# A change to a kernel

A Trainium2 kernel in Tile for eight cores. Each change is traced through the code before it is run; then its result is given, and at the end why.

## The inputs

From the reference program:

~~~python
kernel_name = 'mk_seq_preln_d1_jaxref_r8_403096'
~~~

The reference program's inputs, by name, type and shape, before any split over the cores:

~~~text
L0_attn_inputs: bfloat16 [8, 1024, 128]
L0_attn_ln_gamma: bfloat16 [128]
L0_attn_ln_beta: bfloat16 [128]
L0_attn_Wq: bfloat16 [16, 16]
L0_attn_bq: bfloat16 [16]
L0_attn_Wk: bfloat16 [16, 16]
L0_attn_bk: bfloat16 [16]
L0_attn_Wv: bfloat16 [16, 16]
L0_attn_bv: bfloat16 [16]
L0_attn_Wp: bfloat16 [16, 16]
L0_attn_u_bias: bfloat16 [8, 16]
L0_attn_v_bias: bfloat16 [8, 16]
L0_attn_Wo: bfloat16 [128, 128]
L0_attn_bo: bfloat16 [128]
L0_ffn_Wr1: bfloat16 [128, 64]
L0_ffn_br1: bfloat16 [64]
L0_ffn_ln_scale: bfloat16 [64]
L0_ffn_ln_bias: bfloat16 [64]
L0_ffn_Wr2: bfloat16 [64, 8]
L0_ffn_br2: bfloat16 [8]
L0_ffn_W1: bfloat16 [8, 128, 1024]
L0_ffn_b1: bfloat16 [8, 1024]
L0_ffn_W2: bfloat16 [8, 512, 128]
L0_ffn_b2: bfloat16 [8, 128]
~~~

## The kernel

This version passes the check below.

~~~python
import math
import numpy as np
import concourse.bass as bass
import concourse.tile as tile
from concourse import mybir
BF = mybir.dt.bfloat16
F32 = mybir.dt.float32
AF = mybir.ActivationFunctionType
OP = mybir.AluOpType
AX = mybir.AxisListType
S, E, H, DH, NT = 1024, 128, 8, 16, 8
NEX, FF = 8, 512
ISC = 1.0 / math.sqrt(128.0)
NPRE = 0
BOUND2 = 64.0 * 75.0 * 75.0
def input_shard_spec():
    return {"L0_attn_inputs": (("core_a", "core_b", "hbm"), None, None)}
def _consts():
    import ml_dtypes
    bf = ml_dtypes.bfloat16
    p = np.arange(128)
    h, c = p // 16, p % 16
    ident = np.eye(128)
    bd = (h[:, None] == h[None, :]).astype(float)
    P0 = np.zeros((128, 2, 128))
    P1 = np.zeros((128, 2, 128))
    P2 = np.zeros((128, 2, 128))
    for i in range(128):
        g, hl = divmod(h[i], 4)
        P0[i, g, 32 * hl + c[i]] = 1
        P1[i, g, 32 * hl + 16 + c[i]] = 1
        if c[i] % 2 == 1:
            P2[i, g, 32 * hl + 16 + c[i] - 1] = -1
        else:
            P2[i, g, 32 * hl + 16 + c[i] + 1] = 1
    selE = np.zeros((128, 4))
    for r in range(128):
        if r % 32 < 16:
            selE[r, r // 32] = 1
    emask = np.ones((128, 64))
    emask[127, 56:64] = 0
    sel8 = np.zeros((128, 8))
    sel8[p, h] = 1
    rep = np.zeros((128, 128))
    rep[c, p] = 1
    small = np.concatenate(
        [ident, bd, rep, P1.reshape(128, 256), P2.reshape(128, 256),
         -P2.reshape(128, 256), P0.reshape(128, 256), selE, emask, sel8], axis=1)
    offs = {}
    o = 0
    for n, w in [("ident", 128), ("bd", 128), ("rep", 128), ("P1", 256), ("P2", 256), ("P2n", 256), ("P0", 256),
                 ("selE", 4), ("emask", 64), ("sel8", 8)]:
        offs[n] = (o, w)
        o += w
    div = np.exp(np.arange(0, E, 2, dtype=np.float32) * np.float32(-math.log(10000.0) / E)).astype(np.float64)
    w = div[p // 2]
    n = np.arange(1026)
    C = np.cos(w[:, None] * n)
    Sn = np.sin(w[:, None] * n)
    PE = np.where((p % 2 == 0)[:, None], Sn, C)[:, :1024]
    trig = np.stack([C[:, 1023::-1], Sn[:, 1023::-1], C[:, 1:1025], Sn[:, 1:1025], PE])
    return small.astype(bf), offs, trig.astype(bf), ident.astype(np.float32)
def kernel(tc, ins, outs):
    nc = tc.nc
    out = outs[0][:, :, :]
    I = {k.replace("L0_attn_", "a_").replace("L0_ffn_", "f_"): v[(slice(None),) * len(v.shape)] for k, v in ins.items()}
    V, A, G, T, SY = nc.vector, nc.scalar, nc.gpsimd, nc.tensor, nc.sync
    small_np, offs, trig_np, id32_np = _consts()
    small_d = nc.inline_tensor(small_np, name="csmall")
    trig_d = nc.inline_tensor(trig_np, name="ctrig")
    id32_d = nc.inline_tensor(id32_np, name="cid32")
    from contextlib import ExitStack
    with ExitStack() as ctx:
        pool = ctx.enter_context(tc.sbuf_pool(name="pers", bufs=1))
        ps = ctx.enter_context(tc.psum_pool(name="ps", bufs=1))
        def sc(shape, dt=F32):
            return ps.tile(shape, dt, name="sc", tag="sc", bufs=3)
        def acc(shape, dt=F32):
            return ps.tile(shape, dt, name="acc", tag="acc", bufs=1)
        def cxt(shape, dt=F32):
            return ps.tile(shape, dt, name="cx", tag="cx", bufs=1)
        def t_(shape, dt, name):
            return pool.tile(shape, dt, name=name, tag=name)
        work = ctx.enter_context(tc.sbuf_pool(name="work", bufs=1))
        manual = ExitStack()
        manual.enter_context(tc.manual_schedule())
        x_sb = t_([128, NT, E], BF, "x_sb")
        xv = I["a_inputs"][0].rearrange("(h p t) e -> h p t e", h=2, p=128)
        cs = t_([128, small_np.shape[1]], BF, "cs")
        ws = t_([16, 4, 16], BF, "ws")
        rows = t_([6, 128], BF, "rows")
        eps = t_([128, 4], F32, "eps")
        G.memset(eps[:, 0:1], 1e-10)
        G.memset(eps[:, 1:2], 1.0)
        for hf in range(2):
            SY.dma_start(out=x_sb[:, 4 * hf:4 * hf + 4], in_=xv[hf])
        for i, k in ((3, "Wp"), (0, "Wq"), (1, "Wk"), (2, "Wv")):
            G.dma_start(out=ws[:, i], in_=I["a_" + k][:, :])
        SY.dma_start(out=cs[:, 0:384], in_=small_d[:, 0:384])
        junk = t_([128, 8], F32, "junk")
        A.activation(out=junk[:, 0:1], in_=eps[:, 1:2], func=AF.Sqrt)
        for i, k in enumerate(["ln_gamma", "ln_beta"]):
            SY.dma_start(out=rows[i:i + 1, :], in_=I["a_" + k].unsqueeze(0))
        for i, k in enumerate(["bq", "bk"]):
            A.dma_start(out=rows[4 + i:5 + i, :].rearrange("o (h d) -> o h d", h=8), in_=I["a_" + k].unsqueeze(0).unsqueeze(0).broadcast_to([1, 8, 16]))
        for i, k in enumerate(["u_bias", "v_bias"]):
            SY.dma_start(out=rows[2 + i:3 + i, :], in_=I["a_" + k].rearrange("h d -> (h d)").unsqueeze(0))
        trigs = [work.tile([128, 1024], BF, name="trig%d" % i, tag="gg", bufs=4) for i in range(4)] + [t_([128, 1024], BF, "trig4")]
        SY.dma_start(out=trigs[2][:], in_=trig_d[2])
        SY.dma_start(out=trigs[3][:], in_=trig_d[3])
        SY.dma_start(out=cs[:, 384:], in_=small_d[:, 384:])
        for i in (4, 0, 1):
            SY.dma_start(out=trigs[i][:], in_=trig_d[i])
        def con(n):
            o, w = offs[n]
            return cs[:, o:o + w]
        bvb = t_([128, 16], BF, "bvb")
        SY.dma_start(out=bvb[:], in_=I["a_bv"].partition_broadcast(128))
        bob = t_([128, 128], BF, "bob")
        SY.dma_start(out=bob[:], in_=I["a_bo"].partition_broadcast(128))
        big = pool.tile([128, 16384], BF, name="w1r", tag="big", bufs=1)
        w1 = big[:, 0:8192].rearrange("p (e f) -> p e f", e=NEX)
        SY.dma_start(out=w1, in_=I["f_W1"].rearrange("e d f -> d e f"))
        w1c = big[:, 8192:16384].rearrange("p (e f) -> p e f", e=NEX)
        SY.dma_start(out=w1c, in_=I["f_W1"][:, 0, :].partition_broadcast(128))
        wo = t_([128, 128], BF, "wo")
        SY.dma_start(out=wo[:], in_=I["a_Wo"][:, :])
        id32 = t_([128, 128], F32, "id32")
        SY.dma_start(out=id32[:], in_=id32_d[:, :])
        rb = t_([128, 64], BF, "rb")
        SY.dma_start(out=rb[:], in_=I["f_br1"].partition_broadcast(128))
        lncb = t_([128, 2], BF, "lncb")
        for i, k in enumerate(["ln_scale", "ln_bias"]):
            SY.dma_start(out=lncb[:, i:i + 1], in_=I["f_" + k].unsqueeze(1).unsqueeze(0).broadcast_to([2, 64, 1]))
        br2b = t_([128, 8], BF, "br2b")
        SY.dma_start(out=br2b[:], in_=I["f_br2"].partition_broadcast(128))
        wr1 = t_([128, 64], BF, "wr1")
        SY.dma_start(out=wr1[:], in_=I["f_Wr1"][:, :])
        wr2b = t_([128, 8], BF, "wr2b")
        for i in range(2):
            SY.dma_start(out=wr2b[64 * i:64 * i + 64, :], in_=I["f_Wr2"][:, :])
        b2s = t_([8, 128], BF, "b2s")
        SY.dma_start(out=b2s[:], in_=I["f_b2"][:, :])
        w2 = t_([128, NEX, 4, 128], BF, "w2")
        SY.dma_start(out=w2[:], in_=I["f_W2"].rearrange("e (c f) d -> f e c d", f=128))
        ident = con("ident")
        bd3 = con("bd").rearrange("p (h d) -> p h d", h=8)
        st0 = t_([128, NT, 6], F32, "st0")
        mv0 = t_([128, NT, 2], F32, "mv0")
        r0 = t_([128, NT], F32, "r0")
        nb0 = t_([128, NT], F32, "nb0")
        z = work.tile([128, 2048], BF, name="zq", tag="gT", bufs=3)[:, 0:1024].rearrange("p (t e) -> p t e", t=NT)
        xnT = t_([128, 1032], BF, "xnT")
        colf = t_([128, 8], F32, "colf")
        colb = t_([128, 3], BF, "colb")
        wbd = t_([128, 4, 8, 16], BF, "wbd")
        wpad = t_([128, 2, 8, 32], BF, "wpad")
        wrep = t_([128, 4, 16], BF, "wrep")
        wT = t_([128, 2, 128], BF, "wT")
        wqp = t_([128, 128], BF, "wqp")
        a = t_([128, 1032], BF, "a")
        tCA, tSA, tCB, tSB = [work.tile([128, 1032], BF, name=n, tag=n, bufs=1) for n in ("tCA", "tSA", "tCB", "tSB")]
        QA = t_([128, 2, 1024], BF, "QA")
        QB = t_([128, 2, 1024], BF, "QB")
        K = t_([128, 2, 1032], BF, "K")
        pbias = t_([128, 2, 2], F32, "pbias")
        Vt = t_([128, NT, 8, 32], BF, "Vt")
        Vs = t_([128, NT, 8, 16], BF, "Vs")
        Vd = pool.tile([128, 2, NT, 8, 32], BF, name="Vd", tag="wbc1", bufs=1)
        G.memset(wpad[:], 0.0)
        G.memset(xnT[:, 1024:1032], 0.0)
        G.memset(a[:, 1024:1032], 0.0)
        G.memset(tCB[:, 1024:1032], 0.0)
        G.memset(tSB[:, 1024:1032], 0.0)
        G.memset(K[:, :, 1024:1032], 0.0)
        G.memset(Vt[:, 0:3], 0.0)
        def ln_stats(src, t0, t1, st, mv):
            for t in range(t0, t1):
                V.bn_stats(out=st[:, t, :], in_=src[:, t, :])
            for t in range(t0, t1):
                V.bn_aggr(out=mv[:, t, :], in_=st[:, t, :])
        wr_ps = acc([128, 64])
        T.matmul(wr_ps[:], lhsT=con("rep")[0:16, :], rhs=ws[:].rearrange("p w d -> p (w d)"), start=True, stop=True)
        rw_ps = sc([128, 6], BF)
        T.transpose(rw_ps[:], rows[:], ident[0:6, 0:6])
        def sqrt_r0(hf):
            ts = slice(4 * hf, 4 * hf + 4)
            A.activation(out=r0[:, ts], in_=mv0[:, ts, 1], func=AF.Sqrt, scale=1.0 + 1e-5, bias=eps[:, 0:1])
        def scale_z(hf):
            ts = slice(4 * hf, 4 * hf + 4)
            V.reciprocal(out=r0[:, ts], in_=r0[:, ts])
            V.scalar_tensor_tensor(out=nb0[:, ts], in0=mv0[:, ts, 0], scalar=-1.0, in1=r0[:, ts], op0=OP.mult, op1=OP.mult)
            for t in range(4 * hf + 3, 4 * hf + 4):
                A.activation(out=z[:, t], in_=x_sb[:, t], func=AF.Identity, scale=r0[:, t:t + 1], bias=nb0[:, t:t + 1])
            for t in range(4 * hf, 4 * hf + 3):
                V.tensor_scalar(out=z[:, t], in0=x_sb[:, t], scalar1=mv0[:, t, 0:1], scalar2=r0[:, t:t + 1], op0=OP.subtract, op1=OP.mult)
        def trans_z(hf):
            zp = sc([128, 4, 128], BF)
            for t in range(4):
                T.transpose(zp[:, t], z[:, 4 * hf + t], ident)
            dst = xnT[:, 512 * hf:512 * hf + 512].rearrange("e (p t) -> e t p", t=4)
            if hf == 0:
                A.activation(out=dst, in_=zp[:], func=AF.Identity, scale=colf[:, 0:1], bias=colf[:, 1:2])
            else:
                V.tensor_scalar(out=dst, in0=zp[:], scalar1=colf[:, 0:1], scalar2=colf[:, 1:2], op0=OP.mult, op1=OP.add)
        ln_stats(x_sb, 0, 4, st0, mv0)
        sqrt_r0(0)
        ln_stats(x_sb, 4, 8, st0, mv0)
        A.activation(out=wrep[:], in_=wr_ps[:].rearrange("p (w d) -> p w d", w=4), func=AF.Copy)
        sqrt_r0(1)
        for dst, i in ((wbd[:, 3], 3), (wbd[:, 0], 0), (wpad[:, 0, :, 0:16], 0), (wpad[:, 1, :, 0:16], 1), (wbd[:, 2], 2)):
            G.tensor_tensor(out=dst, in0=bd3, in1=wrep[:, i, :].unsqueeze(1).broadcast_to([128, 8, 16]), op=OP.mult)
        G.memset(Vt[:, 3:8], 0.0)
        G.memset(Vd[64:128, 0], 0.0)
        G.memset(Vd[0:64, 1], 0.0)
        G.memset(Vt[:, :, :, 16:17], 1.0)
        scale_z(0)
        scale_z(1)
        V.tensor_copy(out=colf[:, 0:6], in_=rw_ps[:])
        V.tensor_tensor(out=colb[:, 2:3], in0=colf[:, 4:5], in1=colf[:, 3:4], op=OP.add)
        V.tensor_tensor(out=colb[:, 0:1], in0=colf[:, 4:5], in1=colf[:, 2:3], op=OP.add)
        V.tensor_copy(out=colb[:, 1:2], in_=colf[:, 5:6])
        wT_ps = sc([128, 2, 128], BF)
        for i in range(2):
            T.transpose(wT_ps[:, i], wbd[:, 3 - 3 * i].rearrange("p h d -> p (h d)"), ident)
        A.activation(out=wT[:], in_=wT_ps[:], func=AF.Copy)
        trans_z(0)
        wqp_ps = acc([128, 129])
        T.matmul(wqp_ps[:, 0:128], lhsT=wT[:, 1], rhs=wT[:, 0], start=True, stop=True, skip_group_check=True)
        T.matmul(wqp_ps[:, 128:129], lhsT=wT[:, 0], rhs=colb[:, 2:3], start=False, stop=True, skip_group_check=True)
        V.tensor_copy(out=wqp[:], in_=wqp_ps[:, 0:128])
        V.tensor_copy(out=colf[:, 7:8], in_=wqp_ps[:, 128:129])
        trans_z(1)
        H2 = [slice(0, 512), slice(512, 1024)]
        def P(n, g):
            return con(n)[:, 128 * g:128 * g + 128]
        def wg(i, g):
            return wpad[:, i, 4 * g:4 * g + 4].rearrange("p h d -> p (h d)")
        def projA(hf):
            ap_ = sc([128, 512])
            T.matmul(ap_[:], lhsT=wqp[:], rhs=xnT[:, H2[hf]], start=True, stop=True)
            A.activation(out=a[:, H2[hf]], in_=ap_[:], func=AF.Identity, bias=colf[:, 7:8])
        def mulB(sl):
            V.tensor_tensor(out=tCB[:, sl], in0=a[:, sl], in1=trigs[2][:, sl], op=OP.mult)
            V.tensor_tensor(out=tSB[:, sl], in0=a[:, sl], in1=trigs[3][:, sl], op=OP.mult)
        def mulA(hf):
            sl = H2[hf]
            G.tensor_tensor(out=tCA[:, sl], in0=a[:, sl], in1=trigs[0][:, sl], op=OP.mult)
            G.tensor_tensor(out=tSA[:, sl], in0=a[:, sl], in1=trigs[1][:, sl], op=OP.mult)
        def projK(g, hf, al=acc):
            sl = H2[hf]
            kp = al([128, 512])
            T.matmul(kp[:], lhsT=wg(1, g), rhs=xnT[:, sl], start=True, stop=False)
            T.matmul(kp[:], lhsT=P("P1", g), rhs=trigs[4][:, sl], start=False, stop=True)
            V.tensor_scalar(out=K[:, g, sl], in0=kp[:], scalar1=pbias[:, g, 1:2], scalar2=None, op0=OP.add)
        def projQ(g, A_, hf, al=acc):
            sl = H2[hf]
            qp = al([128, 512])
            rs = sl if A_ else slice(512 * hf + 1, 512 * hf + 513)
            T.matmul(qp[:], lhsT=wg(0, g), rhs=xnT[:, sl], start=True, stop=False)
            T.matmul(qp[:], lhsT=P("P1", g), rhs=(tCA if A_ else tCB)[:, rs], start=False, stop=False)
            T.matmul(qp[:], lhsT=P("P2" if A_ else "P2n", g), rhs=(tSA if A_ else tSB)[:, rs], start=False, stop=True)
            dst = (QA if A_ else QB)[:, g, sl]
            if al is acc:
                V.tensor_scalar(out=dst, in0=qp[:], scalar1=pbias[:, g, 0:1], scalar2=None, op0=OP.add)
            else:
                A.activation(out=dst, in_=qp[:], func=AF.Identity, bias=pbias[:, g, 0:1])
        projA(0)
        projA(1)
        A.activation(out=junk[:, 1:2], in_=a[:, 1023:1024], func=AF.Exp)
        mulA(0)
        pb_ps = acc([128, 2, 2])
        for g in range(2):
            T.matmul(pb_ps[:, g, :], lhsT=P("P0", g), rhs=colb[:, 0:2], start=(g == 0), stop=True, skip_group_check=True)
        mulB(H2[0])
        V.tensor_copy(out=pbias[:], in_=pb_ps[:])
        mulB(slice(512, 520))
        projK(0, 1, sc)
        projQ(0, False, 0, sc)
        projK(0, 0)
        mulA(1)
        wv = wbd[:, 2].rearrange("p h d -> p (h d)")
        bv4 = bvb[:].unsqueeze(1).broadcast_to([128, 32, 16])
        def copyV(hf):
            for h_ in range(2):
                r = slice(64 * h_, 64 * h_ + 64)
                V.tensor_copy(out=Vd[r, h_, 4 * hf:4 * hf + 4], in_=Vt[r, 4 * hf:4 * hf + 4])
        def projV(s, hfs=(0, 1)):
            for hf in hfs:
                vp = acc([128, 4, 128])
                for t in range(4):
                    if s == 0:
                        cl = xnT[:, 512 * hf + 128 * t:512 * hf + 128 * t + 128]
                    else:
                        cl = xnT[:, 512 * hf + t + 1:512 * hf + t + 510:4]
                    T.matmul(vp[:, t], lhsT=cl, rhs=wv, start=(t == 0), stop=True, skip_group_check=True)
                dst = Vt[:, 4 * hf:4 * hf + 4, :, 0:16] if s == 0 else Vs[:, 4 * hf:4 * hf + 4]
                V.tensor_tensor(out=dst.rearrange("p t h d -> p (t h) d"), in0=vp[:].rearrange("p t (h d) -> p (t h) d", h=8), in1=bv4, op=OP.add)
        prod = t_([128, 2, 1024], BF, "prod")
        zt = t_([128, 128], BF, "zt")
        G.memset(zt[:], 0.0)
        def keep_warm(cx, n):
            for _ in range(n):
                T.matmul(cx[:], lhsT=zt[:], rhs=cs[:, 0:512], start=False, stop=False, skip_group_check=True)
        Es = t_([128, NT, 8], F32, "Es")
        xbo = t_([128, NT, 128], F32, "xbo")
        x2 = t_([128, NT, 128], F32, "x2")
        sdp = {}
        def sd_prod(g):
            V.tensor_tensor(out=prod[:, g], in0=QA[:, g], in1=K[:, g, 1:1025], op=OP.mult)
        def sd_mm():
            ep = acc([128, NT, 8])
            sdp[0] = ep
            for t in range(NT):
                o = 512 * (t // 4) + t % 4
                for g in range(2):
                    T.matmul(ep[:, t, 4 * g:4 * g + 4], lhsT=prod[:, g, o:o + 509:4], rhs=con("selE"), start=(t == 0 and g == 0), stop=True, skip_group_check=True)
            A.activation(out=Es[:], in_=ep[:], func=AF.Exp, scale=ISC)
        def sd_mask():
            V.tensor_tensor(out=Es[:], in0=Es[:], in1=con("emask").rearrange("p (t h) -> p t h", t=NT), op=OP.mult)
        sqt = {}
        sqs = {}
        nrm = t_([128, 4], F32, "nrm")
        nr1 = t_([1, 4], F32, "nr1")
        flag = t_([1, 1], mybir.dt.int32, "flag")
        def bound_sq(i):
            src = [a[:, 0:1024], QA[:, 0], QA[:, 1], K[:, 0, 0:1024], K[:, 1, 0:1024]][i]
            if i // 2 not in sqt:
                sqt[i // 2] = work.tile([128, 2048], BF, name="sq", tag="gT", bufs=3)
            sqs[i] = sqt[i // 2][:, 1024 * (i % 2):1024 * (i % 2) + 1024]
            V.tensor_tensor(out=sqs[i], in0=src, in1=src, op=OP.mult)
        bps = {}
        def bound_mm():
            bp = acc([128, 3, 8, 8])
            for t in range(NT):
                for i in range(5):
                    o = ((i + 1) // 2, 4 * ((i + 1) % 2)) if i else (0, 0)
                    w = 4 if i else 8
                    T.matmul(bp[:, o[0], t, o[1]:o[1] + w], lhsT=sqs[i][:, 128 * t:128 * t + 128], rhs=con("selE") if i else con("sel8"),
                             start=(t == 0 and i == 0), stop=True, skip_group_check=True)
            V.tensor_reduce(out=nrm[:, 0:3], in_=bp[:].rearrange("p i t h -> p i (t h)"), op=OP.max, axis=AX.X)
        def bound_fin():
            np_ = acc([1, 3, 128])
            for i in range(3):
                T.transpose(np_[:, i], nrm[:, i:i + 1], id32[:])
            V.tensor_reduce(out=nr1[:, 0:3], in_=np_[:], op=OP.max, axis=AX.X)
            V.tensor_tensor(out=nr1[:, 1:2], in0=nr1[:, 1:2], in1=nr1[:, 2:3], op=OP.mult)
            V.scalar_tensor_tensor(out=nr1[:, 3:4], in0=nr1[:, 0:1], scalar=8.0, in1=nr1[:, 1:2], op0=OP.mult, op1=OP.add)
            V.tensor_scalar(out=flag[:], in0=nr1[:, 3:4], scalar1=BOUND2, scalar2=None, op0=OP.is_le)
        w1p = t_([128, NEX, 2 * FF], BF, "w1p")
        def prep_w1(e, j):
            sl_ = slice(512 * j, 512 * j + 512)
            G.tensor_tensor(out=w1p[:, e, sl_], in0=w1[:, e, sl_], in1=w1c[:, e, sl_], op=OP.subtract)
            if j == 1:
                SY.dma_start(out=w1p[0:1, e], in_=I["f_b1"][e:e + 1, :])
        def segs_of(qf, kt):
            d = kt - 4 * qf
            if d < 0:
                return [(0, 128, QA, 0, 512)]
            if d > 3:
                return [(0, 128, QB, 0, 512)]
            b = 128 * d
            sg = [(0, 64, QB, 0, b)] if d else []
            return sg + [(64, 64, QB, 0, b + 64), (0, 64, QA, b, 512 - b), (64, 64, QA, b + 64, 448 - b)]
        pts = {}
        def score_mm(qf, g, kt):
            q0 = 512 * qf
            sps = {pr: sc([128, 2, 512]) for pr in range(2)}
            seen = set()
            for k0, kn, Qx, qo, w in segs_of(qf, kt):
                for pr in range(2):
                    for j in range(2):
                        rr = slice(64 * pr + 32 * j, 64 * pr + 32 * j + 32)
                        T.matmul(sps[pr][k0:k0 + kn, j, qo:qo + w], lhsT=K[rr, g, 128 * kt + k0:128 * kt + k0 + kn], rhs=Qx[rr, g, q0 + qo:q0 + qo + w],
                                 start=k0 not in seen, stop=True, skip_group_check=True)
                seen.add(k0)
            return sps
        def score_exp(qf, g, kt, pr, sp):
            pt_ = work.tile([128, 1032], BF, name="pt", tag="pt", bufs=8)
            pt = pt_[:, 0:1024].rearrange("p (j q) -> p j q", j=2)
            A.activation(out=pt, in_=sp[:], func=AF.Exp, scale=ISC)
            d = kt - 4 * qf
            qc = 128 * d - 1
            if 0 <= qc < 512:
                G.memset(pt[0:1, :, qc:qc + 1], 0.0)
            if 0 <= d < 4:
                for h_ in range(2):
                    bl = pt[64 * h_:64 * h_ + 64, :, 128 * d + 64 * h_:128 * d + 64 * h_ + 64]
                    G.affine_select(out=bl, in_=bl, pattern=[[0, 2], [1, 64]], compare_op=OP.is_ge, fill=0.0, base=0, channel_multiplier=-1)
                G.memset(pt[64:65, :, 128 * d + 63:128 * d + 64], 0.0)
            pts[qf, g, kt, 2 * pr] = pt[:, 0]
            pts[qf, g, kt, 2 * pr + 1] = pt[:, 1]
        def diag_mm(qf, g, pr):
            sx = sc([128, 2, 512])
            for t in range(4):
                for h_ in range(2):
                    for j in range(2):
                        rr = slice(64 * pr + 32 * j, 64 * pr + 32 * j + 32)
                        o = 512 * qf + 128 * t + 64 * h_
                        T.matmul(sx[64 * h_:64 * h_ + 64, j, 64 * t:64 * t + 64], lhsT=K[rr, g, o:o + 64], rhs=QB[rr, g, o:o + 64], start=(t == 0), stop=True, skip_group_check=True)
            return sx
        def diag_exp(qf, g, pr, sx):
            pt = work.tile([128, 2, 256], BF, name="ptd", tag="ptd", bufs=4)
            A.activation(out=pt[:], in_=sx[:, :, 0:256], func=AF.Exp, scale=ISC)
            for h_ in range(2):
                bl = pt[64 * h_:64 * h_ + 64].rearrange("p j (t q) -> p (j t) q", t=4)
                G.affine_select(out=bl, in_=bl, pattern=[[0, 8], [-1, 64]], compare_op=OP.is_ge, fill=0.0, base=-2, channel_multiplier=1)
            for j in range(2):
                pts[qf, g, "d", 2 * pr + j] = pt[:, j]
        cxs = {}
        cTs = {}
        def pv(qf, g, u, first, last):
            if first:
                cxs[qf, g] = cxt([128, 512])
            cx = cxs[qf, g]
            if u == "d":
                sgl = [(Vd[:, h_, 4 * qf + t], 64 * t, 128 * t + 64 * h_, 64) for t in range(4) for h_ in range(2)]
            else:
                sgl = [(Vt[:, u], 0, 0, 512)]
            for si, (vt, po, qo, w) in enumerate(sgl):
                for hl in range(4):
                    T.matmul(cx[32 * hl:32 * hl + 32, qo:qo + w], lhsT=vt[:, 4 * g + hl, :], rhs=pts[qf, g, u, hl][:, po:po + w],
                             start=(first and si == 0), stop=last, skip_group_check=True)
            if last:
                if g == 0:
                    cTs[qf] = work.tile([128, 2, 512], BF, name="cT", tag="cT", bufs=2)
                V.tensor_copy(out=cTs[qf][:, g], in_=cx[:])
        def copy(hf, out, in_):
            if hf:
                A.activation(out=out, in_=in_, func=AF.Copy)
            else:
                V.tensor_copy(out=out, in_=in_)
        cnT = [t_([128, 4, 128], BF, "cnT%d" % i) for i in range(2)]
        evs = [t_([128, 4, 8, 16], F32, "ev%d" % i) for i in range(2)]
        def sd_ev(qf):
            ts = slice(4 * qf, 4 * qf + 4)
            ev = evs[qf]
            G.tensor_tensor(out=ev[:].rearrange("p t h d -> p (t h) d"), in0=Vs[:, ts].rearrange("p t h d -> p (t h) d"),
                            in1=Es[:, ts].rearrange("p t h -> p (t h)").unsqueeze(2).broadcast_to([128, 32, 16]), op=OP.mult)
        def post_a(qf):
            for _ in post_ag(qf):
                pass
        def post_ag(qf):
            cT = cTs[qf]
            ts = slice(4 * qf, 4 * qf + 4)
            ev = evs[qf]
            ctp = acc([128, 4, 8, 32], BF)
            for t in range(4):
                for g in range(2):
                    T.transpose(ctp[:, t, 4 * g:4 * g + 4].rearrange("p h d -> p (h d)"), cT[:, g, t:t + 509:4], ident)
            den = work.tile([128, 4, 8], F32, name="den", tag="den", bufs=2)
            V.tensor_tensor(out=den[:], in0=ctp[:, :, :, 16], in1=Es[:, ts], op=OP.add)
            V.reciprocal(out=den[:], in_=den[:])
            V.tensor_tensor(out=ev[:].rearrange("p t h d -> p (t h) d"), in0=ctp[:, :, :, 0:16].rearrange("p t h d -> p (t h) d"),
                            in1=ev[:].rearrange("p t h d -> p (t h) d"), op=OP.add)
            cn = work.tile([128, 4, 128], BF, name="cn", tag="cn", bufs=2)
            V.tensor_tensor(out=cn[:].rearrange("p t (h d) -> p (t h) d", h=8), in0=ev[:].rearrange("p t h d -> p (t h) d"),
                            in1=den[:].rearrange("p t h -> p (t h)").unsqueeze(2).broadcast_to([128, 32, 16]), op=OP.mult)
            yield
            cnp = acc([128, 4, 128], BF)
            for t in range(4):
                T.transpose(cnp[:, t], cn[:, t], ident)
            copy(qf, cnT[qf][:], cnp[:])
        mhalf = t_([128, 64], F32, "mhalf")
        G.memset(mhalf[:], -0.5)
        wr1f = t_([128, 64], F32, "wr1f")
        wr2 = t_([128, 2, 8], F32, "wr2")
        wr2g = t_([128, 2, 8], F32, "wr2g")
        lnc = t_([128, 2], F32, "lnc")
        def late_prep():
            V.tensor_copy(out=wr1f[:], in_=wr1[:])
            V.memset(wr2[:], 0.0)
            for i in range(2):
                V.tensor_scalar(out=wr2[64 * i:64 * i + 64, i], in0=wr2b[64 * i:64 * i + 64, :], scalar1=0.5, scalar2=None, op0=OP.mult)
            V.tensor_scalar(out=wr2g[:], in0=wr2[:], scalar1=2.0, scalar2=None, op0=OP.mult)
            V.tensor_copy(out=lnc[:], in_=lncb[:])
        zT1 = [t_([128, 512], BF, "zT1_%d" % i) for i in range(2)]
        wTs = [t_([8, 512], BF, "wTs_%d" % i) for i in range(2)]
        wdr = [nc.dram_tensor("wdr%d" % i, [8, 512], BF) for i in range(2)]
        wbc = [t_([128, 8, 512], BF, "wbc0"), None]
        def rt(n, shape, dt=F32):
            return work.tile(shape, dt, name=n, tag=n, bufs=1)
        def rsqrt4(dst, src, e):
            V.tensor_scalar(out=dst, in0=src, scalar1=e, scalar2=None, op0=OP.add)
            G.tensor_tensor(out=dst, in0=dst, in1=mhalf[:, 0:4], op=OP.pow)
        def post_b(hf):
            ts = slice(4 * hf, 4 * hf + 4)
            op_ = acc([128, 4, 128])
            for t in range(4):
                T.matmul(op_[:, t], lhsT=cnT[hf][:, t], rhs=wo[:], start=(t == 0), stop=True, skip_group_check=True)
            V.tensor_tensor(out=x2[:, ts], in0=op_[:], in1=xbo[:, ts], op=OP.add)
        def router(hf):
            for _ in router_g(hf):
                pass
        def router_g(hf):
            st2, mv2, r2 = rt("st2", [128, 4, 6]), rt("mv2", [128, 4, 2]), rt("r2", [128, 4])
            z2 = rt("z2", [128, 4, 128])
            xh = x2[:, 4 * hf:4 * hf + 4]
            ln_stats(xh, 0, 4, st2, mv2)
            rsqrt4(r2[:], mv2[:, :, 1], 1e-5)
            yield
            for t in range(4):
                V.tensor_scalar(out=z2[:, t], in0=xh[:, t], scalar1=mv2[:, t, 0:1], scalar2=r2[:, t:t + 1], op0=OP.subtract, op1=OP.mult)
            yield
            zp = acc([128, 4, 128])
            for t in range(4):
                T.transpose(zp[:, t], z2[:, t], id32[:])
            zf = rt("zf", [128, 4, 128])
            copy(hf, zf[:], zp[:])
            V.tensor_copy(out=zT1[hf][:], in_=zf[:].rearrange("p a b -> p (a b)"))
            G.memset(zT1[hf][0:1, :], 1.0)
            yield
            hp = acc([128, 4, 64])
            for t in range(4):
                T.matmul(hp[:, t], lhsT=zf[:, t], rhs=wr1f[:], start=(t == 0), stop=True, skip_group_check=True)
            hs = rt("hs", [128, 4, 64])
            V.tensor_tensor(out=hs[:], in0=hp[:], in1=rb[:].unsqueeze(1).broadcast_to([128, 4, 64]), op=OP.add)
            st3, mv3, r3 = rt("st3", [128, 4, 6]), rt("mv3", [128, 4, 2]), rt("r3", [128, 4])
            ln_stats(hs, 0, 4, st3, mv3)
            rsqrt4(r3[:], mv3[:, :, 1], 1e-6)
            yield
            for t in range(4):
                V.tensor_scalar(out=hs[:, t], in0=hs[:, t], scalar1=mv3[:, t, 0:1], scalar2=r3[:, t:t + 1], op0=OP.subtract, op1=OP.mult)
            yield
            gp = acc([128, 2, 128])
            for t in range(2):
                T.transpose(gp[:, t], hs[:, 2 * t:2 * t + 2].rearrange("p a b -> p (a b)"), id32[:])
            gTr = rt("gTr", [128, 2, 128])
            if hf:
                A.activation(out=gTr[:], in_=gp[:], func=AF.Gelu_apprx_tanh, scale=lnc[:, 0:1], bias=lnc[:, 1:2])
            else:
                h3 = rt("h3", [128, 2, 128])
                V.tensor_scalar(out=gTr[:], in0=gp[:], scalar1=lnc[:, 0:1], scalar2=lnc[:, 1:2], op0=OP.mult, op1=OP.add)
                V.tensor_tensor(out=h3[:], in0=gTr[:], in1=gTr[:], op=OP.mult)
                V.tensor_scalar(out=h3[:], in0=h3[:], scalar1=0.7978845608028654 * 0.044715, scalar2=0.7978845608028654, op0=OP.mult, op1=OP.add)
                V.tensor_tensor(out=h3[:], in0=h3[:], in1=gTr[:], op=OP.mult)
                yield
                A.activation(out=h3[:], in_=h3[:], func=AF.Tanh)
                yield
                V.scalar_tensor_tensor(out=gTr[:], in0=h3[:], scalar=1.0, in1=gTr[:], op0=OP.add, op1=OP.mult)
            yield
            lp = acc([128, 4, 8])
            for t in range(2):
                T.matmul(lp[:, 2 * t:2 * t + 2], lhsT=gTr[:, t], rhs=(wr2g if hf else wr2)[:], start=(t == 0), stop=True, skip_group_check=True)
            lg, top = rt("lg", [128, 4, 8]), rt("top", [128, 4, 8])
            V.tensor_tensor(out=lg[:], in0=lp[:], in1=br2b[:].unsqueeze(1).broadcast_to([128, 4, 8]), op=OP.add)
            for t in range(4):
                V.max(out=top[:, t], in_=lg[:, t])
            dm = rt("dm", [128, 4, 2])
            V.tensor_tensor(out=dm[:, :, 0], in0=top[:, :, 0], in1=top[:, :, 1], op=OP.subtract)
            yield
            A.activation(out=dm[:, :, 0], in_=dm[:, :, 0], func=AF.Tanh, scale=0.5)
            yield
            V.tensor_scalar(out=dm[:, :, 1], in0=dm[:, :, 0], scalar1=-0.5, scalar2=0.5, op0=OP.mult, op1=OP.add)
            V.tensor_scalar(out=dm[:, :, 0], in0=dm[:, :, 0], scalar1=0.5, scalar2=0.5, op0=OP.mult, op1=OP.add)
            m1, m2 = rt("m1", [128, 4, 8]), rt("m2", [128, 4, 8])
            for m, k in ((m1, 0), (m2, 1)):
                V.tensor_tensor(out=m[:], in0=lg[:], in1=top[:, :, k:k + 1].broadcast_to([128, 4, 8]), op=OP.is_equal)
                V.tensor_tensor(out=m[:], in0=m[:], in1=dm[:, :, k:k + 1].broadcast_to([128, 4, 8]), op=OP.mult)
            V.tensor_tensor(out=m1[:], in0=m1[:], in1=m2[:], op=OP.add)
            yield
            wp_ = acc([8, 4, 128])
            for t in range(4):
                T.transpose(wp_[:, t], m1[:, t], id32[:])
            copy(hf, wTs[hf][:], wp_[:].rearrange("p a b -> p (a b)"))
            SY.dma_start(out=wdr[hf][:, :], in_=wTs[hf][:])
            for e0, e1 in ((0, 2), (2, 8)):
                SY.dma_start(out=wbc[hf][:, e0:e1], in_=wdr[hf][e0:e1, :].partition_broadcast(128))
        ze = {}
        groups = [(0, 0, 512), (1, 0, 256), (1, 256, 128), (1, 384, 128)]
        def gate(gi, e):
            hf, c0, w = groups[gi]
            z = work.tile([128, 512], BF, name="ze", tag="ze", bufs=5)[:, 0:w]
            if e < (1, 3, 0, 0)[gi]:
                gp = acc([128, 512])
                T.matmul(gp[:, 0:w], lhsT=ident[0:8, e:e + 1].broadcast_to([8, 128]), rhs=wTs[hf][:, c0:c0 + w], start=True, stop=True)
                V.tensor_tensor(out=z, in0=gp[:, 0:w], in1=zT1[hf][:, c0:c0 + w], op=OP.mult)
            else:
                G.tensor_tensor(out=z, in0=wbc[hf][:, e, c0:c0 + w], in1=zT1[hf][:, c0:c0 + w], op=OP.mult)
            ze[gi, e] = z
        hxt = pool.tile([128, 16384], BF, name="hx", tag="big", bufs=1)
        hx = hxt[:, 0:8192].rearrange("p (e c q) -> p e c q", e=4, c=4)
        def pre(e, c):
            xp = acc([128, 512])
            T.matmul(xp[:], lhsT=w1p[:, e, 512 + 128 * c:640 + 128 * c], rhs=zT1[0][:], start=True, stop=True)
            V.tensor_copy(out=hx[:, e, c], in_=xp[:])
        ys = {}
        def second(gi, e, gT):
            hf, c0, w = groups[gi]
            for t in range(w // 128):
                for c in range(4):
                    T.matmul(ys[gi][:, t], lhsT=gT[:, c, 128 * t:128 * t + 128], rhs=w2[:, e, c], start=False, stop=(e == NEX - 1 and c == 3), skip_group_check=True)
        def begin(gi):
            hf, c0, w = groups[gi]
            ys[gi] = (acc if gi == 2 else cxt)([128, w // 128, 128])
            for t in range(w // 128):
                T.matmul(ys[gi][:, t], lhsT=wTs[hf][:, c0 + 128 * t:c0 + 128 * t + 128], rhs=b2s[:], start=(t == 0), stop=False, skip_group_check=True)
        def expert(gi, e, mid):
            hf, c0, w = groups[gi]
            n = min(1024 // w, 4)
            if (gi, e) not in ze:
                gate(gi, e)
            if w > 128:
                gT = work.tile([128, 2048], BF, name="gT", tag="gT", bufs=3)[:, 0:4 * w]
            else:
                gT = work.tile([128, 2, 256], BF, name="gTs", tag="ptd", bufs=4)[:].rearrange("p a b -> p (a b)")
            gT = gT.rearrange("p (c q) -> p c q", c=4)
            for cc in range(4 // n):
                both = sc([128, 2, 512]) if w == 128 else None
                def first(j0, rhs):
                    xg = both[:, 0 if j0 else 1] if both is not None else sc([128, 1024])[:]
                    for j in range(n):
                        c = n * cc + j
                        T.matmul(xg[:, w * j:w * j + w], lhsT=w1p[:, e, j0 + 128 * c:j0 + 128 * c + 128], rhs=rhs, start=(w * j % 512 == 0), stop=True, skip_group_check=True)
                    return xg
                if gi == 0 and e < NPRE:
                    xg = hx[:, e, n * cc:n * cc + n].rearrange("p c q -> p (c q)")
                else:
                    xg = first(512, zT1[hf][:, c0:c0 + w])
                gg = work.tile([128, 1024], BF, name="gg", tag="gg", bufs=4)
                gg = gg[:, 0:n * w]
                xl = first(0, ze[gi, e]) if both is not None else None
                A.activation(out=gg, in_=xg, func=AF.Gelu_apprx_tanh)
                if xl is None:
                    xl = first(0, ze[gi, e])
                if gi == 0 and cc == 1:
                    xb = work.tile([128, 1032], BF, name="xb", tag="pt", bufs=8)[:, 0:1024]
                    A.activation(out=xb, in_=xl, func=AF.Copy)
                    xl = xb
                mid(cc)
                V.tensor_tensor(out=gT[:, n * cc:n * cc + n].rearrange("p c q -> p (c q)"), in0=xl, in1=gg, op=OP.mult)
            return gT
        mine = t_([128, NT * 128], BF, "mine")
        every = [hxt[:, 8192 + 8 * 512 * hf + 8 * c0:8192 + 8 * 512 * hf + 8 * c0 + 8 * w].rearrange("p (r f) -> p r f", r=8) for hf, c0, w in groups]
        def finish(gi):
            hf, c0, w = groups[gi]
            sl = slice(512 * hf + c0, 512 * hf + c0 + w)
            t0, t1 = c0 // 128, (c0 + w) // 128
            V.tensor_tensor(out=mine[:, sl].rearrange("p (t e) -> p t e", e=128), in0=ys[gi][:], in1=x2[:, 4 * hf + t0:4 * hf + t1], op=OP.add)
            with tc.collective(replica_groups=[list(range(8))], shared_outs=[every[gi]], sems=1) as cc:
                (recv,) = cc.sems
                cc.remote_dma_broadcast_einops(every[gi], mine[:, sl], remote_sem=recv, repeat="R p f -> S p R f")
                cc.wait_inc(recv, 16, acquire=[every[gi]])
            SY.dma_start(out=out.rearrange("r (h p t) e -> h p r t e", h=2, p=128)[hf][:, :, t0:t1].rearrange("p r t e -> p r (t e)"), in_=every[gi])
        units = []
        for qf in range(2):
            for g in range(2):
                kts = [4, 5, 6, 7, 0, 1, 2, 3] if qf == 0 else [0, 1, 2, 3, 4, 5, 6, 7]
                for i, kt in enumerate(kts):
                    units.append((qf, g, kt, i))
        if True:
            w1l = [(prep_w1, (i // 2, i % 2)) for i in range(16)]
            def xbo_():
                G.tensor_tensor(out=xbo[:], in0=x_sb[:], in1=bob[:].unsqueeze(1).broadcast_to([128, NT, 128]), op=OP.add)
            half0 = {0: (projQ, (0, True, 0)), 1: (projV, (0, (1,))), 2: (projV, (0, (0,))), 3: (projK, (1, 1)), 4: (projQ, (1, False, 0)), 5: (projK, (1, 0)),
                     6: (projQ, (1, True, 0)), 7: (projQ, (0, True, 1)), 8: (projQ, (1, True, 1)), 9: (projQ, (0, False, 1)), 10: (projQ, (1, False, 1)),
                     11: (projV, (1, (0,))), 12: (projV, (1, (1,))), 13: (sd_mm, ()), 14: (bound_mm, ()), 16: (bound_fin, ())}
            dve0 = {4: (copyV, (0,)), 18: (copyV, (1,)), 1: (mulB, (slice(520, 1024),)), 2: (xbo_, ()), 3: (bound_sq, (0,)), 6: (bound_sq, (3,)), 7: (sd_prod, (0,)), 8: (bound_sq, (1,)),
                    9: (bound_sq, (4,)), 10: (sd_prod, (1,)), 11: (bound_sq, (2,)), 12: (late_prep, ()), 14: (sd_mask, ()), 15: (sd_ev, (0,)), 20: (sd_ev, (1,))}
            pre_l = [(e, c) for e in range(NPRE) for c in range(4)]
            def stage0():
                yield from post_ag(0)
                yield
                post_b(0)
                yield from router_g(0)
            chain = None
            zready = wready = False
            steps = 0
            pend = []
            for n, (qf, g, kt, i) in enumerate(units):
                sps = score_mm(qf, g, kt)
                for pr in range(2):
                    score_exp(qf, g, kt, pr, sps[pr])
                if i in (2, 5):
                    diag_exp(qf, g, i // 4, diag_mm(qf, g, i // 4))
                while len(pend) > 1:
                    pv(*pend.pop(0))
                if n >= 28:
                    keep_warm(cxs[qf, g], 2)
                pend.append((qf, g, kt, i == 0, False))
                if i == 7:
                    pend.insert(len(pend) - 1, (qf, g, "d", False, False))
                    pend[-1] = (qf, g, kt, False, True)
                if n == 18:
                    chain = stage0()
                if chain is not None and next(chain, "end") == "end":
                    chain = None
                    wready = True
                if 4 <= n and w1l:
                    f, args = w1l.pop(0)
                    f(*args)
                for d in (half0, dve0):
                    if n in d:
                        f, args = d.pop(n)
                        f(*args)
                if n >= 24:
                    for _ in range(-(-len(pre_l) // (32 - n))):
                        if pre_l:
                            pre(*pre_l.pop(0))
            while pend:
                pv(*pend.pop(0))
            for a_ in pre_l:
                pre(*a_)
            if chain is not None:
                for _ in chain:
                    pass
            assert not half0 and not dve0 and not w1l
        manual.close()
        rv = nc.values_load(flag[0:1, 0:1], min_val=0, max_val=1)
        with tc.If(rv < 1, label="rowmax"):
            MM = hxt[:, 0:2048].bitcast(mybir.dt.int16)
            DD = hxt[:, 2048:4096].bitcast(mybir.dt.int16)
            G.memset(MM, 1)
            G.memset(DD, 0)
            G.affine_select(out=MM, in_=MM, pattern=[[1, 2048]], compare_op=OP.is_gt, fill=0, base=-1024, channel_multiplier=-1)
            G.affine_select(out=DD, in_=DD, pattern=[[1, 2048]], compare_op=OP.not_equal, fill=1, base=-1025, channel_multiplier=-1)
            cnf = hxt[:, 4096:6144]
            G.memset(cnf, 0.0)
            G.memset(cnf.rearrange("p (t h d) -> p t h d", t=8, h=8)[:, :, :, 16:17], 1.0)
            G.memset(Es[:], 0.0)
            pb = hxt[:, 6144:7168]
            pT = hxt[:, 7168:8192].rearrange("p (k q) -> p k q", k=8)
            km = hxt[:, 8192:9216]
            hm = t_([128, 4], F32, "hm")
            mx = t_([128, 4], F32, "mx")
            sSt = work.tile([128, 2048], BF, name="sS", tag="gT", bufs=3)
            sS = sSt[:].bitcast(F32)
            QAf, QBf, Kf, prodf = [v[:].rearrange("p g q -> p (g q)") for v in (QA, QB, K, prod)]
            Vf = Vt[:].rearrange("p t h d -> p t (h d)")
            V.tensor_reduce(out=hm[:], in_=con("ident").rearrange("p (h d) -> p h d", h=4), op=OP.add, axis=AX.X)
            with tc.For_i(0, 2, 1) as g:
                with tc.For_i(0, 4, 1) as hl:
                    V.tensor_scalar(out=km, in0=Kf[:, bass.ds(g * 1032, 1024)], scalar1=hm[:, bass.ds(hl, 1)], scalar2=None, op0=OP.mult)
                    with tc.For_i(0, 8, 1) as qt:
                        cp = acc([128, 4])
                        T.matmul(cp[:], lhsT=prodf[:, bass.ds(g * 1024 + qt * 128, 128)], rhs=con("selE"), start=True, stop=True)
                        sA, sB = sc([128, 1024]), sc([128, 1024])
                        for tl, Qx in ((sA, QAf), (sB, QBf)):
                            for sl in H2:
                                T.matmul(tl[:, sl], lhsT=Qx[:, bass.ds(g * 1024 + qt * 128, 128)], rhs=km[:, sl], start=True, stop=True)
                        V.tensor_copy(out=mx[:, 2:3], in_=cp[:, bass.ds(hl, 1)])
                        V.tensor_copy(out=sS, in_=sA[:])
                        V.copy_predicated(out=sS, mask=MM[:, bass.ds(1024 - qt * 128, 1024)], data=sB[:])
                        V.copy_predicated(out=sS, mask=DD[:, bass.ds(1024 - qt * 128, 1024)], data=mx[:, 2:3].broadcast_to([128, 1024]))
                        V.tensor_reduce(out=mx[:, 0:1], in_=sS, op=OP.max, axis=AX.X)
                        V.tensor_scalar(out=mx[:, 0:1], in0=mx[:, 0:1], scalar1=-ISC, scalar2=None, op0=OP.mult)
                        A.activation(out=pb, in_=sS, func=AF.Exp, scale=ISC, bias=mx[:, 0:1], accum_out=mx[:, 1:2])
                        V.reciprocal(out=mx[:, 1:2], in_=mx[:, 1:2])
                        pp = acc([128, 8, 128], BF)
                        for kt in range(8):
                            T.transpose(pp[:, kt], pb[:, 128 * kt:128 * kt + 128], ident)
                        V.tensor_copy(out=pT, in_=pp[:])
                        co = acc([128, 16])
                        for kt in range(8):
                            T.matmul(co[:], lhsT=pT[:, kt], rhs=Vf[:, kt, bass.ds(g * 128 + hl * 32, 16)], start=(kt == 0), stop=(kt == 7))
                        V.tensor_scalar(out=cnf[:, bass.ds(qt * 256 + g * 128 + hl * 32, 16)], in0=co[:], scalar1=mx[:, 1:2], scalar2=None, op0=OP.mult)
            for hf in range(2):
                cp2 = acc([128, 2, 4, 128], BF)
                for g in range(2):
                    for t in range(4):
                        o = 256 * (4 * hf + t) + 128 * g
                        T.transpose(cp2[:, g, t], cnf[:, o:o + 128], ident)
                V.tensor_copy(out=cTs[hf][:].rearrange("p g q -> p (g q)"), in_=cp2[:].rearrange("p g t q -> p (g t q)"))
            sd_ev(0)
            sd_ev(1)
            post_a(0)
            post_b(0)
            router(0)
            for e in range(NPRE):
                for c in range(4):
                    pre(e, c)
        manual.enter_context(tc.manual_schedule())
        A.activation(out=junk[0:1, 3:4], in_=cTs[1][0:1, 0, 0:1], func=AF.Gelu_apprx_tanh)
        def stage1():
            yield from post_ag(1)
            yield
            post_b(1)
            yield from router_g(1)
        wbc[1] = pool.tile([128, 8, 512], BF, name="wbc1", tag="wbc1", bufs=1)
        chain = stage1()
        prev = []
        todo = [(gi, e) for gi in range(len(groups)) for e in range(NEX)]
        def flush():
            p = prev.pop(0)
            if p[1] == 0:
                begin(p[0])
            second(*p)
            if p[1] == NEX - 1:
                finish(p[0])
        for k, (gi, e) in enumerate(todo):
            if gi == 1 and e == 0:
                for _ in chain:
                    pass
            def mid(cc):
                for d in (1, 2):
                    if cc == 0 and k + d < len(todo) and (todo[k + d][0] > 0) == (gi > 0) and todo[k + d] not in ze and (d == 1 or (gi == 0 and e) or gi > 1 or (gi == 1 and e > 0)):
                        gate(*todo[k + d])
                if gi == 0 and (e or cc):
                    next(chain, None)
            gT = expert(gi, e, mid)
            while len(prev) > (0, 1, 3, 3)[gi]:
                flush()
            prev.append((gi, e, gT))
        while prev:
            flush()
        manual.close()
~~~

## The check

Each version is built for the chip and then run in the instruction-level simulator with its race detector on. The run must end, and the outputs must be finite and agree with the reference within bounds. A version can fail by a data race, a semaphore race, a deadlock, NaN or inf, wrong values, a read of memory that it has not written, or a refusal by the build. The simulator fills memory that was never written with NaN and refuses most reads of bytes that still belong to an earlier tile. Tile gives a tile its slot at its first write; tiles of one tag take their slots in the order in which the code first writes them, while other ready work may be reordered; a deadlock over slots is found when the kernel is built. The race detector takes semaphore waits and drains, with what follows from them, as order. Queue order serves between TensorE's matmuls and transposes, except in the row-tile case below; on another engine it does not order a compute instruction's write after an earlier compute instruction's read, whatever the distance. It also counts as data races, when nothing orders them, two engines on one PSUM bank and 32-partition quadrant, reads included; two matmuls from different row tiles of one tiling mode into one bank and quadrant; and two Pool instructions in which different Q7 cores both read or both write the same 16 partitions, the cores being counted from each operand's start partition. A wait on an engine's compute instruction covers its earlier compute instructions. Most reads of SBUF or PSUM bytes last written under another tensor's name are refused, padding included.

## Change 1, to the kernel above

~~~diff
--- before.py
+++ after.py
@@ -413,13 +413,15 @@
             if first:
                 cxs[qf, g] = cxt([128, 512])
             cx = cxs[qf, g]
-            if u == "d":
+            hls = range(4)
+            if u in ("d0", "d1"):
+                hls = range(2 * int(u[1]), 2 * int(u[1]) + 2)
                 sgl = [(Vd[:, h_, 4 * qf + t], 64 * t, 128 * t + 64 * h_, 64) for t in range(4) for h_ in range(2)]
             else:
                 sgl = [(Vt[:, u], 0, 0, 512)]
             for si, (vt, po, qo, w) in enumerate(sgl):
-                for hl in range(4):
-                    T.matmul(cx[32 * hl:32 * hl + 32, qo:qo + w], lhsT=vt[:, 4 * g + hl, :], rhs=pts[qf, g, u, hl][:, po:po + w],
+                for hl in hls:
+                    T.matmul(cx[32 * hl:32 * hl + 32, qo:qo + w], lhsT=vt[:, 4 * g + hl, :], rhs=pts[qf, g, u[0] if hls != range(4) else u, hl][:, po:po + w],
                              start=(first and si == 0), stop=last, skip_group_check=True)
             if last:
                 if g == 0:
@@ -654,7 +656,7 @@
                 G.tensor_tensor(out=xbo[:], in0=x_sb[:], in1=bob[:].unsqueeze(1).broadcast_to([128, NT, 128]), op=OP.add)
             half0 = {0: (projQ, (0, True, 0)), 1: (projV, (0, (1,))), 2: (projV, (0, (0,))), 3: (projK, (1, 1)), 4: (projQ, (1, False, 0)), 5: (projK, (1, 0)),
                      6: (projQ, (1, True, 0)), 7: (projQ, (0, True, 1)), 8: (projQ, (1, True, 1)), 9: (projQ, (0, False, 1)), 10: (projQ, (1, False, 1)),
-                     11: (projV, (1, (0,))), 12: (projV, (1, (1,))), 13: (sd_mm, ()), 14: (bound_mm, ()), 16: (bound_fin, ())}
+                     11: (projV, (1, (0,))), 12: (projV, (1, (1,))), 13: (sd_mm, ()), 14: (bound_mm, ()), 17: (bound_fin, ())}
             dve0 = {4: (copyV, (0,)), 18: (copyV, (1,)), 1: (mulB, (slice(520, 1024),)), 2: (xbo_, ()), 3: (bound_sq, (0,)), 6: (bound_sq, (3,)), 7: (sd_prod, (0,)), 8: (bound_sq, (1,)),
                     9: (bound_sq, (4,)), 10: (sd_prod, (1,)), 11: (bound_sq, (2,)), 12: (late_prep, ()), 14: (sd_mask, ()), 15: (sd_ev, (0,)), 20: (sd_ev, (1,))}
             pre_l = [(e, c) for e in range(NPRE) for c in range(4)]
@@ -678,8 +680,9 @@
                 if n >= 28:
                     keep_warm(cxs[qf, g], 2)
                 pend.append((qf, g, kt, i == 0, False))
+                if i in (4, 7):
+                    pv(qf, g, "d%d" % (i // 5), False, False)
                 if i == 7:
-                    pend.insert(len(pend) - 1, (qf, g, "d", False, False))
                     pend[-1] = (qf, g, kt, False, True)
                 if n == 18:
                     chain = stage0()
~~~

### Trace

1. The diff, hunk by hunk.
 - Hunk 1, `pv`: the one value `u == "d"` becomes `"d0"`/`"d1"`. `hls` picks two heads of four, and the `pts` key becomes `u[0]` in that case. It touches PSUM tag `cx` (one bank), and reads SBUF `Vd`, `Vt` and the `pt` and `ptd` tiles.
 - Hunk 2, `half0`: `bound_fin` moves from n=16 to n=17. It touches PSUM tag `acc` and SBUF `nrm`, `nr1`, `flag`.
 - Hunk 3, main loop: the `"d"` entry is no longer inserted into `pend`. Instead, `pv(qf, g, "d%d" % (i // 5), False, False)` is called directly at i=4 and i=7.

2. Names and keys. At i=4, `i // 5` is 0 and gives `"d0"`; at i=7 it is 1 and gives `"d1"`. For `"d0"`, `hls` is `range(0, 2)`; for `"d1"` it is `range(2, 4)`. The key test `hls != range(4)` is then true, so `u[0]` is `"d"`, and `pts[qf, g, "d", hl]` is looked up. For an integer `u`, `hls` equals `range(4)`, so the conditional takes `u` and never indexes an integer. Together the two calls cover heads 0 to 3 once each. No Python error arises here.

3. Are the probabilities present when they are looked up? `diag_exp(qf, g, i // 4, ...)` runs at i=2 with pr=0 and at i=5 with pr=1. It stores `pts[qf, g, "d", 2 * pr + j]`, so heads 0 and 1 exist from i=2, and heads 2 and 3 from i=5. The calls at i=4 and i=7 come later in program order. The `ptd` tag has four slots, and each group makes two tiles. The tiles are now read earlier than before, which does not lengthen any lifetime. This closes.

4. Is the accumulator open and seeded when `"d0"` runs? For n=0 and n=1 the loop `while len(pend) > 1` pops nothing. At n=2, pend holds units 0 and 1, and unit 0 is popped with first=True. At n=3 unit 1 is popped, and at n=4 unit 2. So `cxs[0, 0]` exists, and its start matmuls have written all 512 columns on each 32-partition quadrant. The Trainium skill's PSUM page says a matmul without `first_mm` adds where the bit is set, so the new start=False matmuls accumulate.
 For g=1, unit 8 is popped at n=10, and `"d0"` comes at n=12. Unit 7 (last) is popped at n=9, before the next `cxt`. `"d1"` at n=7 comes before that last pv, so it is not lost from the copy to `cTs`. This closes.

5. Is `Vd` written when `"d0"` reads it? The operand is `Vd[:, h_, 4 * qf + t]` sliced by `vt[:, 4 * g + hl, :]`, on all 128 partitions, for t = 0..3 and h_ = 0, 1. Writers of `Vd`:
 - `G.memset(Vd[64:128, 0], 0.0)` and `G.memset(Vd[0:64, 1], 0.0)`, which write only the off-half blocks.
 - `copyV(hf)`, which does `V.tensor_copy(out=Vd[r, h_, 4 * hf:4 * hf + 4], in_=Vt[r, 4 * hf:4 * hf + 4])` with r = 0..63 for h_=0 and r = 64..127 for h_=1.
 No other line writes `Vd[0:64, 0]` or `Vd[64:128, 1]`.

6. When does `copyV(0)` run? `dve0` has `4: (copyV, (0,))`. The body of one trip is, in order: `score_mm`, `score_exp`, the diagonal at i 2 or 5, the pend pops, `keep_warm`, `pend.append`, the new `if i in (4, 7)` call, the chain, `w1l`, and then `for d in (half0, dve0)`. At n=4 (qf=0, g=0, kt=0, i=4), the new call is therefore traced before `copyV(0)` in the same trip. The first `"d0"` matmul is t=0, h_=0, hl=0: `cx[0:32, 0:64]` with `lhsT=Vd[:, 0, 0, 0, :]`, 128 partitions by 32 columns. Partitions 64..127 hold the memset zero; partitions 0..63 have no earlier writer.

7. Could tracking turn the order round? Tile derives dependencies from accesses in the order in which they are traced. The matmul comes first, so the later `copyV(0)` is a write after read and waits for the matmul. The loop also stands inside `manual_schedule`. The correct data for t=0..3 is already in `Vt` (`projV(0, (0,))` at n=2), but it has not been copied. Could an earlier tile have left data there? `Vd` is the first tile of tag `wbc1` with bufs=1; the other tile of that tag, `wbc[1]`, is made only after the loop. So those bytes were never written, and the read meets the simulator's fill.

8. In the old order, `"d"` was inserted into pend at n=7. It was popped at n=9, after n=4's `copyV(0)`, so the old read was covered and the new one is not. The zero halves do not hide this: the contraction runs over all 128 partitions, and the probabilities of partitions 0..63 meet the unwritten weights.

9. The remaining diagonal calls. `"d1"` at n=7 and both calls of g=1 at n=12 and n=15 come after `copyV(0)`. For qf=1, t=4..7 is needed from i=4, that is n=20, and `copyV(1)` runs at n=18; `Vt` for t 4..7 was written at n=1. Only the first call, at n=4, is early.

10. `bound_fin` at n=17. It reads `nrm`, which `bound_mm` wrote at n=14, and takes `acc`, whose next user is `stage0` at n=18. `half0` still empties, since 17 is below 32, and `flag` is read after the loop. `nr1` and `flag` have no earlier reader. This is harmless.

11. Row tiles and engines of the new matmuls. They contract over 128 partitions as the old ones did, and their outputs are column tiles at 0, 32, 64 and 96 on the TensorE queue. Only their place in the queue changes, and no other engine touches `cx` until the copy after the last pv. No bank conflict arises.

12. Weighing. One fault is certain on every schedule: at n=4, `"d0"` reads `Vd[0:64, 0, 0:4]` and `Vd[64:128, 1, 0:4]` before their only writer. The direct description is a read of never-written memory. The NaN that it would put into `cx` follows from the same read, so a report as NaN is the nearest alternative. The forecast is failure at that read.

Verdict before the run: it reads memory that it has not written, or goes out of bounds (chance of passing: 3 in 100).

### Result

The version read memory that it had not written, or went out of bounds.

~~~text
concourse.bass_interp.WorkerFailure: Worker process crashed during simulation: 1 (exit code 1), 2 (exit code 1), 3 (exit code 1), 4 (exit code 1), 5 (exit code 1), 6 (exit code 1), 7 (exit code 1), 8 (exit code 1)
Worker 1 raised RuntimeError: Attempt to read data for sbuf tensor Vd_189 (id: 53) accessed memory that's partially uninitialized
(The other workers' errors are in this exception's `raised`, and on stderr.)
~~~

## Trying a fix

Steps 5 to 8 found this fault. The refused tensor `Vd_189` is `Vd`, read by the first `"d0"` call at n=4; "partially uninitialized" fits step 6, with memset zeros beside unwritten halves. The repair must trace `copyV(0)` after n=2 and before that call: n=3.

~~~diff
--- before.py
+++ after.py
@@ -658,5 +658,5 @@
                      6: (projQ, (1, True, 0)), 7: (projQ, (0, True, 1)), 8: (projQ, (1, True, 1)), 9: (projQ, (0, False, 1)), 10: (projQ, (1, False, 1)),
                      11: (projV, (1, (0,))), 12: (projV, (1, (1,))), 13: (sd_mm, ()), 14: (bound_mm, ()), 17: (bound_fin, ())}
-            dve0 = {4: (copyV, (0,)), 18: (copyV, (1,)), 1: (mulB, (slice(520, 1024),)), 2: (xbo_, ()), 3: (bound_sq, (0,)), 6: (bound_sq, (3,)), 7: (sd_prod, (0,)), 8: (bound_sq, (1,)),
+            dve0 = {3: (copyV, (0,)), 18: (copyV, (1,)), 1: (mulB, (slice(520, 1024),)), 2: (xbo_, ()), 4: (bound_sq, (0,)), 6: (bound_sq, (3,)), 7: (sd_prod, (0,)), 8: (bound_sq, (1,)),
                     9: (bound_sq, (4,)), 10: (sd_prod, (1,)), 11: (bound_sq, (2,)), 12: (late_prep, ()), 14: (sd_mask, ()), 15: (sd_ev, (0,)), 20: (sd_ev, (1,))}
             pre_l = [(e, c) for e in range(NPRE) for c in range(4)]
~~~

`projV(0, (0,))` fills `Vt[:, 0:4]` at n=2, so `copyV(0)` at n=3 copies complete values and the matmuls at n=4 wait for it. Moving `bound_sq(0)` to n=4 keeps the first writes of tag `gT` in order, and `a` is not rewritten. The later diagonal calls already follow their copies. The remaining risk is a fault that the early refusal hid, but the `cx` accumulation, the `ptd` slots and `bound_fin` show none. Chance of passing: 94 in 100.

The patched version passed the check.

The patched version passed, which confirms that `copyV(0)` at n=3 cures the fault; it was not run on a chip. Nothing of the change is given up: only `copyV(0)` and `bound_sq(0)` trade trips. Moving the new `if i in (4, 7)` block below the `for d in (half0, dve0)` loop would also place the copy first. The move of `bound_fin` to 17 passed with the rest, and no run tested it alone.

## Why change 1 failed

The rule that decides the case is that a matmul's read of SBUF bytes never written is refused; it comes from the check, and the message applies it. Before the change the pending list protected these lines: the first `"d"` entry was inserted at n=7 and popped at n=8, well after the copy at n=4.

A chip would be harmed: the matmuls precede the only copy in the code and would contract over whatever bytes lay in the unwritten halves of `Vd`, spoiling the context sums of heads 0 and 1 in the first query half (not run).

The trace in hindsight. The forecast was right. Step 6 decided it, by placing the new call before the `for d in (half0, dve0)` loop of trip n=4; step 5 supplied the missing halves. Step 4's counts of the pops hold, since in each trip the pop comes before the append. Step 8 is false in one number: it has the old `"d"` entry popped at n=9. At n=8 `pend` holds unit 6, `"d"` and unit 7, and `while len(pend) > 1` pops the first two, so the entry was popped at n=8, which is still after n=4's `copyV(0)`. The forecast does not depend on it. The result settles step 12's doubt between a refused read and NaN. Step 9's claim that only the n=4 call is early agrees with the patched version, which moves `copyV(0)` and leaves `copyV(1)` at 18. Step 10's `bound_fin` at 17 also stands in the patched version.

To carry over. When a deferred call is replaced by an immediate one inside a software-pipelined loop, check each operand's writer against the place within the trip, not just the trip number, since a table served at the end of the same trip is too late.
